# A change to a kernel

A Trainium2 kernel in raw Bass. Each change is traced through the code before it is run; then its result is given, and at the end why.

## The inputs

The reference program's inputs, by name, type and shape:

~~~text
dense_ctx: float32 [2048, 16]
ids: int32 [2048, 32]
tbl_0: float32 [12500, 16]
tbl_1: float32 [1000, 16]
tbl_2: float32 [1250, 16]
tbl_3: float32 [1000, 16]
tbl_4: float32 [1000, 16]
tbl_5: float32 [12500, 16]
tbl_6: float32 [1250, 16]
tbl_7: float32 [125000, 16]
tbl_8: float32 [125000, 16]
tbl_9: float32 [12500, 16]
tbl_10: float32 [12500, 16]
tbl_11: float32 [1000, 16]
tbl_12: float32 [1250, 16]
tbl_13: float32 [125000, 16]
tbl_14: float32 [1250, 16]
tbl_15: float32 [125000, 16]
tbl_16: float32 [1250, 16]
tbl_17: float32 [125000, 16]
tbl_18: float32 [1000, 16]
tbl_19: float32 [1250, 16]
tbl_20: float32 [1250, 16]
tbl_21: float32 [1250, 16]
tbl_22: float32 [1250, 16]
tbl_23: float32 [1000, 16]
tbl_24: float32 [1000, 16]
tbl_25: float32 [1250, 16]
tbl_26: float32 [12500, 16]
tbl_27: float32 [125000, 16]
tbl_28: float32 [12500, 16]
tbl_29: float32 [125000, 16]
tbl_30: float32 [125000, 16]
tbl_31: float32 [125000, 16]
W_top1: float32 [512, 512]
b_top1: float32 [512]
W_top2: float32 [512, 256]
b_top2: float32 [256]
W_top3: float32 [256, 1]
~~~

## The kernel

This version passes the check below. Lines that stand in the diff are not repeated here, as marked.

~~~python
from contextlib import ExitStack
import concourse.bass as bass
from concourse import mybir
P = 128
B, F, D = 2048, 32, 16
N_DENSE, H1, H2 = 16, 512, 256
N_PAIRS = F * (F - 1) // 2
TILES = B // P
HALF_TILES = TILES // 2
WRAP = F // 2
# ... lines 11 to 19 stand in the diff
I32 = mybir.dt.int32
ALU = mybir.AluOpType
ACT = mybir.ActivationFunctionType
# ... lines 23 to 38 stand in the diff
    for k in range(1, F // 2 + 1):
        for i in range(F if k < F // 2 else F // 2):
            a, b = sorted((FIELDS[i], FIELDS[(i + k) % F]))
            rows.append(a * (2 * F - a - 1) // 2 + b - a - 1)
    return rows + list(range(N_PAIRS, N_PAIRS + N_DENSE))
def dlrm_tower(nc, dense, ids, small_ids, ids_dram, w1_rows, tables, w1, b1, w2, b2, w3, out):
    with ExitStack() as ctx:
        def sb(name, shape, dt=F32):
            return ctx.enter_context(nc.sbuf_tensor(name, shape, dt))
        def sem(name):
# ... lines 49 to 59 stand in the diff
        last_onehot = sb("last_onehot", [ROWS, 2, 2, B], BF16)
        looked_up = sb("looked_up", [P, B], BF16)
        add_parts = sb("add_parts", [P, 2 * D], BF16)
        prod = sb("prod", [P, CHUNKS, P * D])
        ids_int = prod[:, 0:2, :].bitcast(I32)
# ... lines 65 to 73 stand in the diff
        w3_sb = sb("w3_sb", [P, H2 // P])
        b1_sb = sb("b1_sb", [P, H1 // P])
        b2_sb = sb("b2_sb", [P, H2 // P])
        rows_sb = sb("rows_sb", [P, CHUNKS], I32)
        ident = sb("ident", [P, P])
        bank = ctx.enter_context(nc.psum_tensor("bank", [P, 8, 512], F32))
        Z_BANK, H1_BANK, H2_BANK, Y_BANK = 0, 2, 4, 6
        LOOK_BANK, SMALL_BANK = 2, 6
        ids_loaded = sem("ids_loaded")
        rows_loaded = sem("rows_loaded")
        w1_loaded = sem("w1_loaded")
        w_loaded = sem("w_loaded")
        dense_loaded = [sem(f"dense_loaded{i}") for i in range(2)]
        ident_zeroed = sem("ident_zeroed")
        ident_ready = sem("ident_ready")
# ... lines 89 to 95 stand in the diff
        ids_rows_converted = sem("ids_rows_converted")
        ids_stored = sem("ids_stored")
        first_ids_loaded = [sem(f"first_ids_loaded{i}") for i in range(2)]
        first_ids = sem("first_ids")
        pair_ids_loaded = [sem(f"pair_ids_loaded{i}") for i in range(2)]
        first_part = sem("first_part")
        second_part = sem("second_part")
        rests = sem("rests")
        onehot_made = sem("onehot_made")
        onehot_used = sem("onehot_used")
        squared = sem("squared")
        last_made = sem("last_made")
        looked = sem("looked")
        look_copied = sem("look_copied")
        parts_added = sem("parts_added")
        small_copied = sem("small_copied")
        gathered = [sem(f"gathered{i}") for i in range(HALF_TILES)]
        prod_ready = sem("prod_ready")
        turned = sem("turned")
        last_prod = sem("last_prod")
        z_last_ready = sem("z_last_ready")
        z_copied = sem("z_copied")
        h1_ready = sem("h1_ready")
        h1_done = sem("h1_done")
        h2_ready = sem("h2_ready")
        h2_done = sem("h2_done")
        y_ready = sem("y_ready")
# ... lines 123 to 137 stand in the diff
            for i in range(2):
                load_table(i, tab_loaded[0])
            for i in range(2):
# ... lines 141 to 153 stand in the diff
            for t in range(2):
                sp.dma_start(z_last[:, t, LAST:P], dense_v[:, t, :]).then_inc(dense_loaded[t], 16)
            sp.dma_start(w2_sb[:], w2.rearrange("(c p) n -> p c n", p=P)).then_inc(w_loaded, 16)
# ... lines 157 to 176 stand in the diff
        def _(pool):
            nc.gpsimd.memset(ident[:], 0.0).then_inc(ident_zeroed, 1)
            pool.wait_ge(ident_zeroed, 1)
# ... lines 180 to 186 stand in the diff
                v = add_parts[:].rearrange("p (t d) -> p t d", t=2)
                nc.gpsimd.affine_select(out=v, in_=v, compare_op=ALU.not_equal, fill=1.0, base=-k * D,
                                        pattern=[[-HALF, 2], [-1, D]], channel_multiplier=1
                                        ).then_inc(add_parts_steps, 1)
            pool.wait_ge(ids_loaded, 16)
            def gather(t):
                s = t % HALF_TILES
                if t >= HALF_TILES:
                    pool.wait_ge(gathered[s], 16 * len(LARGE))
                for pos, f in enumerate(LARGE, WRAP):
                    nc.gpsimd.indirect_dma_start(
                        emb[:, t, pos * D:(pos + 1) * D], None, tables[f],
                        bass.IndirectOffsetOnAxis(ap=idx[:, t, f:f + 1], axis=0)).then_inc(gathered[s], 16)
            for t in range(TILES):
                gather(t)
                if t == 0:
                    pool.wait_ge(rows_loaded, 16)
                    for c in range(CHUNKS):
                        nc.gpsimd.indirect_dma_start(
                            w1_sb[:, c, :], None, w1,
                            bass.IndirectOffsetOnAxis(ap=rows_sb[:, c:c + 1], axis=0)).then_inc(w1_loaded, 16)
        @block.vector
        def _(dve):
            nc.vector.memset(y[:, 1:2], 0.0).then_inc(turned, CHUNKS - 1)
# ... lines 211 to 223 stand in the diff
                nc.vector.tensor_tensor(t, t, parts[:, slot, :, :, 0:D], ALU.subtract).then_inc(rests, 1)
            def third_part(q, slot):
# ... lines 226 to 256 stand in the diff
                e = emb[:, bass.ds(t, 1), 0:F * D].to_broadcast([P, ks, F * D])
                w = emb[:, bass.ds(t, 1), k0 * D:(k0 + F) * D].to_broadcast([P, ks, F * D])
                shifted = bass.AP(tensor=w.tensor, offset=w.offset, ap=[w.ap[0], [D, ks], w.ap[2]])
                return nc.vector.tensor_tensor(
                    prod[:, c, 0:ks * F * D].rearrange("p (k x) -> p k x", k=ks), e, shifted, ALU.mult)
            with dve.Fori(0, 2) as half:
                dve.wait_ge(small_copied, 2 * PAIRS - 1 + half)
                for s in range(HALF_TILES):
                    t = half * HALF_TILES + s
                    dve.wait_ge(gathered[s], (half + 1) * 16 * len(LARGE))
                    products(t, CHUNKS - 1)
                    half_way = (CHUNK - 1) * F * D
                    nc.vector.tensor_tensor(prod[:, CHUNKS - 1, half_way:LAST * D],
                                            emb[:, bass.ds(t, 1), 0:F * D // 2].rearrange("p a x -> p (a x)"),
                                            emb[:, bass.ds(t, 1), F * D // 2:F * D].rearrange("p a x -> p (a x)"),
                                            ALU.mult).then_inc(last_prod, 1)
                    dve.wait_ge(turned, 3 * t + 1)
                    products(t, 0).then_inc(prod_ready, 1)
                    dve.wait_ge(last_prod, t + 1)
                    nc.vector.tensor_reduce(z_last[:, s % 2, 0:LAST],
                                            prod[:, CHUNKS - 1, 0:LAST * D].rearrange("p (a d) -> p a d", d=D),
                                            AX.X, ALU.add).then_inc(z_last_ready, 1)
                    dve.wait_ge(turned, 3 * t + 2)
                    products(t, 1).then_inc(prod_ready, 1)
                    dve.wait_ge(turned, 3 * t + 3)
                    products(t, 2).then_inc(prod_ready, 1)
                    dve.wait_ge(z_last_ready, t + 1)
        @block.tensor
        def _(pe):
            def sum_chunk(t, s, c):
                pe.wait_ge(prod_ready, 3 * t + c + 1)
                v = prod[:, c, :].rearrange("p (a d) -> p d a", d=D)
                for d in range(D):
                    mm = nc.tensor.matmul(bank[:, Z_BANK + s % 2, c * P:(c + 1) * P], v[:, d, :], ident[:],
                                          start=(d == 0), stop=(d == D - 1), is_transpose=True)
                mm.then_inc(turned, 1)
            def turn_last(t, s):
                pe.wait_ge(z_last_ready, t + 1)
                pe.wait_ge(dense_loaded[s % 2], (t - s % 2) * 8 + 16)
# ... lines 296 to 361 stand in the diff
                    for t in range(HALF_TILES):
                        mm = nc.tensor.matmul(bank[:, SMALL_BANK + h, t * 2 * D:(t + 1) * 2 * D],
                                              looked_up[:, bass.ts(h * HALF_TILES + t, P)], add_parts[:],
                                              start=True, stop=True)
# ... lines 366 to 443 stand in the diff
                    for k in (0, F * D):
                        c = nc.scalar.copy(
# ... lines 446 to 451 stand in the diff
            act.wait_ge(rests, 1)
# ... lines 453 to 482 stand in the diff
    from concourse.bass_utils import run_bass_kernel_spmd
    nc = bacc.Bacc("TRN2", target_bir_lowering=False, num_devices=1)
    arrays = {}
    def given(name, a):
        a = np.ascontiguousarray(a)
        arrays[name] = a
        return nc.dram_tensor(name, a.shape, mybir.dt.from_np(a.dtype), kind="ExternalInput").ap()
    rows = np.array(mlp_input_rows(), np.int32).reshape(CHUNKS, P).T
    tables = [given(f"tbl_{f}", inputs[f"tbl_{f}"]) for f in range(F)]
    assert [inputs[f"tbl_{f}"].shape[0] for f in range(F)] == VOCABS
    small_ids = np.asarray(inputs["ids"]).T[SMALL]
    args = dict(small_ids=given("small_ids", small_ids), dense=given("dense", inputs["dense_ctx"]), ids=given("ids", inputs["ids"]),
                w1_rows=given("w1_rows", rows), tables=tables)
    for short, name in (("w1", "W_top1"), ("w2", "W_top2")):
        args[short] = given(short, inputs[name])
    for short, name in (("b1", "b_top1"), ("b2", "b_top2"), ("w3", "W_top3")):
        args[short] = given(short, np.asarray(inputs[name]).reshape(-1, P).T)
    args["ids_dram"] = nc.dram_tensor("ids_half_dram", (PAIRS, 2 * B), F16, kind="Internal").ap()
    out = nc.dram_tensor("y_out", (B, 1), F32, kind="ExternalOutput").ap()
    dlrm_tower(nc, out=out, **args)
    r = run_bass_kernel_spmd(nc, [arrays], core_ids=[0])
    return r.results[0]["y_out"]
~~~

## The check

Each version is built for the chip and then run in the instruction-level simulator with its race detector on. The run must end, and the outputs must be finite and agree with the reference within bounds. A version can fail by a data race, a semaphore race, a deadlock, NaN or inf, wrong values, a read of memory that it has not written, or a refusal by the build. The simulator fills memory that was never written with NaN and refuses most reads of bytes that still belong to an earlier tile. The race detector takes semaphore waits and drains, with what follows from them, as order. Queue order serves between TensorE's matmuls and transposes, except in the row-tile case below; on another engine it does not order a compute instruction's write after an earlier compute instruction's read, whatever the distance. It also counts as data races, when nothing orders them, two engines on one PSUM bank and 32-partition quadrant, reads included; two matmuls from different row tiles of one tiling mode into one bank and quadrant; and two Pool instructions in which different Q7 cores both read or both write the same 16 partitions, the cores being counted from each operand's start partition. A wait on an engine's compute instruction covers its earlier compute instructions. Most reads of SBUF or PSUM bytes last written under another tensor's name are refused, padding included.

## Change 1, to the kernel above

~~~diff
--- before.py
+++ after.py
@@ -11,9 +11,6 @@
 CHUNK = P // F
 CHUNKS = (N_PAIRS + N_DENSE) // P
 LAST = N_PAIRS - (CHUNKS - 1) * P
-GROUP = 2
-GROUPS = TILES // GROUP
-GB = GROUP * P
 F32 = mybir.dt.float32
 BF16 = mybir.dt.bfloat16
 F16 = mybir.dt.float16
@@ -23,16 +20,17 @@
 AX = mybir.AxisListType
 VOCABS = [12500, 1000, 1250, 1000, 1000, 12500, 1250, 125000, 125000, 12500, 12500, 1000, 1250, 125000, 1250, 125000,
           1250, 125000, 1000, 1250, 1250, 1250, 1250, 1000, 1000, 1250, 12500, 125000, 12500, 125000, 125000, 125000]
-SMALL = sorted(sorted(range(F), key=lambda f: VOCABS[f])[:WRAP], key=lambda f: -VOCABS[f])
+SMALL = [f for f in range(F) if VOCABS[f] == 1250] + [f for f in range(F) if VOCABS[f] == 1000][:6]
 LARGE = [f for f in range(F) if f not in SMALL]
 FIELDS = SMALL + LARGE
-SLICES = 10
-ROWS = max(VOCABS[f] for f in SMALL) // SLICES
-SHORT = sum(VOCABS[f] < ROWS * SLICES for f in SMALL)
+ROWS = 125
 PAIRS = len(SMALL) // 2
 PARTS = 3
 HALF = 64
-OWN = SLICES - 1
+SLICES = [VOCABS[SMALL[2 * q]] // ROWS for q in range(PAIRS)]
+OWN = [n - 1 for n in SLICES]
+MOST = max(SLICES)
+LONG = SLICES.count(MOST)
 RING = 3
 def mlp_input_rows():
     rows = []
@@ -49,11 +47,11 @@
             return ctx.enter_context(nc.semaphore(name))
         emb = sb("emb", [P, TILES, (F + WRAP) * D])
         idx = sb("idx", [P, TILES, F], I32)
-        tab = sb("tab", [ROWS, 2 * PAIRS, SLICES, D])
-        parts = sb("parts", [ROWS, 2, 2, SLICES, HALF], BF16)
-        row_of = sb("row_of", [ROWS, SLICES])
-        row_of_int = sb("row_of_int", [ROWS, SLICES], I32)
-        minus_row = sb("minus_row", [ROWS, 1])
+        tab = sb("tab", [ROWS, 2 * PAIRS, MOST, D])
+        parts = sb("parts", [ROWS, 2, 2, MOST, HALF], BF16)
+        row_of_int = sb("row_of_int", [ROWS, 2, MOST], I32)
+        row_of = sb("row_of", [ROWS, 2, MOST])
+        minus_row = sb("minus_row", [ROWS, 2])
         one = sb("one", [ROWS, 1])
         ids_half = sb("ids_half", [P, 2, 2, B], F16)
         onehot = sb("onehot", [ROWS, RING, 2, B], BF16)
@@ -65,9 +63,9 @@
         ids_rows = prod[0:2 * PAIRS, 2, :].bitcast(I32)
         ids_rows_half = prod[0:2 * PAIRS, 3, 0:B // 2].bitcast(F16)
         z_last = sb("z_last", [P, 2, P])
-        zT = sb("zT", [P, 2, CHUNKS, GB])
-        h1T = sb("h1T", [P, H1 // P, GB])
-        h2T = sb("h2T", [P, H2 // P, GB])
+        zT = sb("zT", [P, 2, CHUNKS, P])
+        h1T = sb("h1T", [P, H1 // P, P])
+        h2T = sb("h2T", [P, H2 // P, P])
         y = sb("y", [1, B])
         w1_sb = sb("w1_sb", [P, CHUNKS, H1])
         w2_sb = sb("w2_sb", [P, H1 // P, H2])
@@ -89,7 +87,6 @@
         row_of_made = sem("row_of_made")
         rows_ready = sem("rows_ready")
         add_parts_steps = sem("add_parts_steps")
-        tab_cleared = sem("tab_cleared")
         parts_cleared = sem("parts_cleared")
         tab_loaded = [sem(f"tab_loaded{i}") for i in range(2)]
         ids_rows_loaded = sem("ids_rows_loaded")
@@ -123,15 +120,19 @@
         y_copied = sem("y_copied")
         stored = sem("stored")
         dense_v = dense.rearrange("(t p) m -> p t m", p=P)
+        def own_before(q):
+            return OWN[0] * q if not isinstance(q, int) else sum(OWN[:q])
         def tile_turned(t):
             return (CHUNKS - 1) * (t + 2)
+        def ring_place(q, c):
+            return (c + (sum(OWN[LONG:q]) if isinstance(q, int) and q > LONG else 0)) % RING
         block = ctx.enter_context(nc.Block())
         @block.sync
         def _(sp):
             def load_table(i, loaded):
-                rows = VOCABS[SMALL[i]] // SLICES
-                sp.dma_start(tab[0:rows, i, :, :].rearrange("p c d -> p (c d)"),
-                             tables[SMALL[i]].rearrange("(p c) d -> p (c d)", c=SLICES)).then_inc(loaded, 16)
+                n = SLICES[i // 2]
+                sp.dma_start(tab[:, i, 0:n, :].rearrange("p c d -> p (c d)"),
+                             tables[SMALL[i]].rearrange("(p c) d -> p (c d)", c=n)).then_inc(loaded, 16)
             def load_pair_ids(q, slot):
                 sp.dma_start(ids_half[:, slot, :, :].rearrange("p i b -> p (i b)"),
                              ids_dram[bass.ds(q, 1), :].to_broadcast([P, 2 * B])).then_inc(pair_ids_loaded[slot], 16)
@@ -141,13 +142,10 @@
                 sp.dma_start(ids_int[:, i, :], small_ids[i:i + 1, :].to_broadcast([P, B])
                              ).then_inc(first_ids_loaded[i], 16)
             sp.dma_start(ids_rows, small_ids).then_inc(ids_rows_loaded, 16)
-            for i in range(2, 2 * PAIRS - SHORT):
+            for i in range(2, 2 * PAIRS):
                 load_table(i, tab_loaded[1])
             sp.wait_ge(ids_rows_converted, 1)
             sp.dma_start(ids_dram.rearrange("q (i b) -> (q i) b", i=2), ids_rows_half).then_inc(ids_stored, 16)
-            sp.wait_ge(tab_cleared, 1)
-            for i in range(2 * PAIRS - SHORT, 2 * PAIRS):
-                load_table(i, tab_loaded[1])
             sp.wait_ge(ids_stored, 16)
             load_pair_ids(1, 1)
             sp.dma_start(rows_sb[:], w1_rows).then_inc(rows_loaded, 16)
@@ -157,20 +155,23 @@
             sp.dma_start(w3_sb[:], w3).then_inc(w_loaded, 16)
             sp.dma_start(b1_sb[:], b1).then_inc(w_loaded, 16)
             sp.dma_start(b2_sb[:], b2).then_inc(w_loaded, 16)
-            with sp.Fori(1, PAIRS // 2) as j:
+            def next_pair_ids(q, slot):
+                sp.wait_ge(onehot_made, 2 * own_before(q - 1))
+                sp.nop(nofuse=True)
+                sp.wait_ge(last_made, 2 * (q - 1))
+                sp.nop(nofuse=True)
+                load_pair_ids(q, slot)
+            with sp.Fori(1, LONG // 2 + 1) as j:
                 for slot in range(2):
-                    q = 2 * j + slot
-                    sp.wait_ge(onehot_made, 2 * OWN * (q - 1))
-                    sp.nop(nofuse=True)
-                    sp.wait_ge(last_made, 2 * (q - 1))
-                    sp.nop(nofuse=True)
-                    load_pair_ids(q, slot)
+                    next_pair_ids(2 * j + slot, slot)
+            for q in range(LONG + 1, PAIRS):
+                next_pair_ids(q, q % 2)
             with sp.Fori(1, TILES // 2) as j:
                 for s in range(2):
                     sp.wait_ge(turned, tile_turned(2 * j + s - 2))
                     sp.dma_start(z_last[:, s, LAST:P], dense_v[:, bass.ds(2 * j + s, 1), :]
                                  ).then_inc(dense_loaded[s], 16)
-            sp.wait_ge(y_copied, GROUPS)
+            sp.wait_ge(y_copied, TILES)
             sp.dma_start(out.rearrange("b o -> o b"), y[:]).then_inc(stored, 16)
             sp.wait_ge(stored, 16)
         @block.gpsimd
@@ -180,7 +181,9 @@
             nc.gpsimd.affine_select(out=ident[:], in_=ident[:], compare_op=ALU.not_equal, fill=1.0, base=0,
                                     pattern=[[-1, P]], channel_multiplier=1).then_inc(ident_ready, 1)
             nc.gpsimd.memset(one[:], 1.0)
-            nc.gpsimd.iota(row_of_int[:], pattern=[[1, SLICES]], base=0, channel_multiplier=SLICES).then_inc(row_of_made, 1)
+            for k, n in enumerate((SLICES[0], SLICES[-1])):
+                nc.gpsimd.iota(row_of_int[:, k, :], pattern=[[1, MOST]], base=0, channel_multiplier=n
+                               ).then_inc(row_of_made, 1)
             nc.gpsimd.memset(add_parts[:], 0.0).then_inc(add_parts_steps, 1)
             for k in range(PARTS):
                 pool.wait_ge(add_parts_steps, k + 1)
@@ -211,13 +214,12 @@
             nc.vector.memset(y[:, 2:3], 0.0).then_inc(z_copied, 2)
             nc.vector.memset(y[:, 3:4], 0.0).then_inc(h1_done, 2)
             nc.vector.memset(y[:, 4:5], 0.0).then_inc(onehot_used, RING)
-            short = 2 * PAIRS - SHORT
-            nc.vector.memset(tab[P - 32:ROWS, short:, :, :], 0.0).then_inc(tab_cleared, 1)
             nc.vector.memset(parts[:, :, :, :, PARTS * D:], 0.0).then_inc(parts_cleared, 1)
-            dve.wait_ge(row_of_made, 1)
+            dve.wait_ge(row_of_made, 2)
             nc.vector.tensor_copy(row_of[:], row_of_int[:]).then_inc(rows_ready, 1)
-            nc.vector.tensor_scalar(minus_row[:], row_of_int[:, OWN:SLICES], -1.0, None, ALU.mult
-                                    ).then_inc(rows_ready, 1)
+            for k, n in enumerate((SLICES[0], SLICES[-1])):
+                nc.vector.tensor_scalar(minus_row[:, k:k + 1], row_of_int[:, k, n - 1:n], -1.0, None, ALU.mult
+                                        ).then_inc(rows_ready, 1)
             def rest_after_first(q, slot):
                 dve.wait_ge(first_part, q + 1)
                 t = tab[:, bass.ds(2 * q, 2), :, :]
@@ -226,31 +228,39 @@
                 dve.wait_ge(second_part, q + 1)
                 nc.vector.tensor_tensor(parts[:, slot, :, :, 2 * D:3 * D], tab[:, bass.ds(2 * q, 2), :, :],
                                         parts[:, slot, :, :, D:2 * D], ALU.subtract).then_inc(rests, 1)
-            def onehots(q, slot, prefetch):
-                for c in range(OWN):
-                    dve.wait_ge(onehot_used, OWN * q + c + 1)
+            def onehot_of(q, slot, c, i, n):
+                long = 0 if n == MOST else 1
+                nc.vector.tensor_scalar(onehot[:, ring_place(q, c), i, :], ids_half[0:ROWS, slot, i, :],
+                                        row_of[:, long, c:c + 1], None, ALU.is_equal).then_inc(onehot_made, 1)
+            def onehots(q, slot, n, start=0):
+                more = not isinstance(q, int) or q < PAIRS - 1
+                for c in range(start, n - 1):
+                    dve.wait_ge(onehot_used, own_before(q) + c + 1)
                     for i in range(2):
-                        nc.vector.tensor_scalar(onehot[:, c % RING, i, :], ids_half[0:ROWS, slot, i, :],
-                                                row_of[:, c:c + 1], None, ALU.is_equal).then_inc(onehot_made, 1)
-                    if prefetch and c == OWN // 2:
+                        onehot_of(q, slot, c, i, n)
+                    if more and c == n // 2 - 1:
                         rest_after_first(q + 1, 1 - slot)
-                    if prefetch and c == OWN - 1:
+                    if more and c == n - 2:
                         third_part(q + 1, 1 - slot)
             rest_after_first(0, 0)
             for i in range(2):
                 dve.wait_ge(first_ids_loaded[i], 16)
                 nc.vector.tensor_copy(ids_half[:, 0, i, :], ids_int[:, i, :]).then_inc(first_ids, 1)
-            third_part(0, 0)
-            dve.wait_ge(rows_ready, 2)
-            dve.wait_ge(first_ids, 2)
-            onehots(0, 0, True)
-            with dve.Fori(0, PAIRS // 2 - 1) as j:
+                if i == 0:
+                    third_part(0, 0)
+                    dve.wait_ge(rows_ready, 3)
+                dve.wait_ge(first_ids, i + 1)
+                for c in range(RING):
+                    onehot_of(0, 0, c, i, SLICES[0])
+            onehots(0, 0, SLICES[0], start=RING)
+            with dve.Fori(0, (LONG - 1) // 2) as j:
                 dve.wait_ge(pair_ids_loaded[1], 16 * j + 16)
-                onehots(2 * j + 1, 1, True)
+                onehots(2 * j + 1, 1, MOST)
                 dve.wait_ge(pair_ids_loaded[0], 16 * j + 16)
-                onehots(2 * j + 2, 0, True)
-            dve.wait_ge(pair_ids_loaded[1], 16 * (PAIRS // 2))
-            onehots(PAIRS - 1, 1, False)
+                onehots(2 * j + 2, 0, MOST)
+            for q in range(LONG, PAIRS):
+                dve.wait_ge(pair_ids_loaded[q % 2], 16 * ((q + 1) // 2))
+                onehots(q, q % 2, SLICES[q])
             def products(t, c):
                 k0 = 1 + c * CHUNK
                 ks = CHUNK if c < CHUNKS - 1 else CHUNK - 1
@@ -296,66 +306,68 @@
                 c = CHUNKS - 1
                 nc.tensor.matmul(bank[:, Z_BANK + s % 2, c * P:(c + 1) * P], z_last[:, s % 2, :], ident[:],
                                  start=True, stop=True, is_transpose=True)
-            def layer1(g, half, n):
-                pe.wait_ge(h1_done, 4 * g + n + 1)
+            def layer1(t, place, n):
+                pe.wait_ge(h1_done, 4 * t + n + 1)
                 for c in range(CHUNKS):
-                    mm = nc.tensor.matmul(bank[:, H1_BANK + n % 2, 0:GB], w1_sb[:, c, n * P:(n + 1) * P],
-                                          zT[:, half, c, :], start=(c == 0), stop=(c == CHUNKS - 1))
+                    mm = nc.tensor.matmul(bank[:, H1_BANK + n % 2, 0:P], w1_sb[:, c, n * P:(n + 1) * P],
+                                          zT[:, place, c, :], start=(c == 0), stop=(c == CHUNKS - 1))
                 mm.then_inc(h1_ready, 1)
-            def layer2(g, m):
+            def layer2(t, m):
                 if m == 0:
-                    pe.wait_ge(h1_done, 4 * g + 4 + 2)
+                    pe.wait_ge(h1_done, 4 * t + 4 + 2)
                 for c in range(H1 // P):
-                    mm = nc.tensor.matmul(bank[:, H2_BANK + m, 0:GB], w2_sb[:, c, m * P:(m + 1) * P],
+                    mm = nc.tensor.matmul(bank[:, H2_BANK + m, 0:P], w2_sb[:, c, m * P:(m + 1) * P],
                                           h1T[:, c, :], start=(c == 0), stop=(c == H1 // P - 1))
                 mm.then_inc(h2_ready, 1)
-            def layer3(g):
-                pe.wait_ge(h2_done, 2 * g + 2)
+            def layer3(t):
+                pe.wait_ge(h2_done, 2 * t + 2)
                 for c in range(H2 // P):
-                    mm = nc.tensor.matmul(bank[0:1, Y_BANK, 0:GB], w3_sb[:, c:c + 1],
+                    mm = nc.tensor.matmul(bank[0:1, Y_BANK, 0:P], w3_sb[:, c:c + 1],
                                           h2T[:, c, :], start=(c == 0), stop=(c == H2 // P - 1))
                 mm.then_inc(y_ready, 1)
-            def group(g, half, mlp):
-                prev = 1 - half
-                t = 2 * g
+            def tile(t, place):
+                mlp = not isinstance(t, int) or t > 0
                 pe.wait_ge(z_copied, t + 1)
-                sum_chunk(t, 0, 0)
+                sum_chunk(t, place, 0)
                 if mlp:
                     pe.wait_ge(z_copied, t + 2)
-                    layer1(g - 1, prev, 0)
-                turn_last(t, 0)
-                sum_chunk(t, 0, 1)
+                    layer1(t - 1, 1 - place, 0)
+                    layer1(t - 1, 1 - place, 1)
+                turn_last(t, place)
                 if mlp:
-                    layer1(g - 1, prev, 1)
-                sum_chunk(t, 0, 2)
+                    layer1(t - 1, 1 - place, 2)
+                    layer1(t - 1, 1 - place, 3)
+                sum_chunk(t, place, 1)
                 if mlp:
-                    layer1(g - 1, prev, 2)
-                pe.wait_ge(z_copied, t + 2)
-                sum_chunk(t + 1, 1, 0)
+                    layer2(t - 1, 0)
+                    layer2(t - 1, 1)
+                sum_chunk(t, place, 2)
                 if mlp:
-                    layer1(g - 1, prev, 3)
-                turn_last(t + 1, 1)
-                sum_chunk(t + 1, 1, 1)
-                if mlp:
-                    layer2(g - 1, 0)
-                    layer2(g - 1, 1)
-                sum_chunk(t + 1, 1, 2)
-                if mlp:
-                    layer3(g - 1)
-            def look_up(q, slot):
+                    layer3(t - 1)
+            def look_up(q, slot, n):
                 pe.wait_ge(rests, 2 * q + 2)
-                for c in range(SLICES):
-                    if c < OWN:
-                        pe.wait_ge(onehot_made, 2 * (OWN * q + c) + 2)
+                for c in range(n):
+                    if c == n - 1:
+                        pe.wait_ge(last_made, 2 * q + 2)
+                    elif isinstance(q, int) and q == 0 and c < RING:
+                        pe.wait_ge(onehot_made, RING + c + 1)
                     else:
-                        pe.wait_ge(last_made, 2 * q + 2)
-                    for g in range(4):
-                        for i in range(2):
-                            hot = onehot[:, c % RING, i, :] if c < OWN else last_onehot[:, slot, i, :]
-                            mm = nc.tensor.matmul(bank[i * HALF:(i + 1) * HALF, LOOK_BANK + g, :],
-                                                  parts[:, slot, i, c, :], hot[:, g * 512:(g + 1) * 512],
-                                                  start=(c == 0), stop=(c == SLICES - 1))
-                    mm.then_inc(onehot_used if c < OWN else looked, 1)
+                        pe.wait_ge(onehot_made, 2 * (own_before(q) + c) + 2)
+                    for h in range(2):
+                        if c == 0 and (not isinstance(q, int) or q > 0):
+                            pe.wait_ge(look_copied, 2 * q - 1 + h)
+                        for g in (2 * h, 2 * h + 1):
+                            for i in range(2):
+                                hot = onehot[:, ring_place(q, c), i, :] if c < n - 1 else last_onehot[:, slot, i, :]
+                                mm = nc.tensor.matmul(bank[i * HALF:(i + 1) * HALF, LOOK_BANK + g, :],
+                                                      parts[:, slot, i, c, :], hot[:, g * 512:(g + 1) * 512],
+                                                      start=(c == 0), stop=(c == n - 1))
+                        if c == n - 1:
+                            mm.then_inc(looked, 1)
+                        elif h == 1:
+                            mm.then_inc(onehot_used, 1)
+                    if c == 1 and (not isinstance(q, int) or q > 0):
+                        whole(q - 1)
             def whole(q):
                 for h in range(2):
                     pe.wait_ge(look_copied, 2 * q + 1 + h)
@@ -366,78 +378,66 @@
                     mm.then_inc(parts_added, 1)
             pe.wait_ge(parts_cleared, 1)
             pe.wait_ge(add_parts_steps, 1 + PARTS)
-            with pe.Fori(0, PAIRS // 2) as j:
-                for slot in range(2):
-                    look_up(2 * j + slot, slot)
-                    whole(2 * j + slot)
+            look_up(0, 0, SLICES[0])
+            with pe.Fori(0, (LONG - 1) // 2) as j:
+                look_up(2 * j + 1, 1, MOST)
+                look_up(2 * j + 2, 0, MOST)
+            for q in range(LONG, PAIRS):
+                look_up(q, q % 2, SLICES[q])
+            whole(PAIRS - 1)
             pe.wait_ge(ident_ready, 1)
-            group(0, 0, False)
+            tile(0, 0)
             pe.wait_ge(w1_loaded, 16 * CHUNKS)
             pe.wait_ge(w_loaded, 64)
-            with pe.Fori(0, GROUPS // 2 - 1) as j:
-                group(2 * j + 1, 1, True)
-                group(2 * j + 2, 0, True)
-            group(GROUPS - 1, 1, True)
+            with pe.Fori(0, TILES // 2 - 1) as j:
+                tile(2 * j + 1, 1)
+                tile(2 * j + 2, 0)
+            tile(TILES - 1, 1)
             pe.wait_ge(z_copied, TILES + 2)
-            for n in range(4):
-                layer1(GROUPS - 1, 1, n)
-            for m in range(2):
-                layer2(GROUPS - 1, m)
-            layer3(GROUPS - 1)
+            for n in range(H1 // P):
+                layer1(TILES - 1, 1, n)
+            for m in range(H2 // P):
+                layer2(TILES - 1, m)
+            layer3(TILES - 1)
         @block.scalar
         def _(act):
-            def copy_z(t, half, s):
+            def copy_z(t, place):
                 act.wait_ge(turned, tile_turned(t))
-                nc.scalar.copy(zT[:, half, :, s * P:(s + 1) * P],
-                               bank[:, Z_BANK + s, :].rearrange("p (c b) -> p c b", c=CHUNKS)
+                nc.scalar.copy(zT[:, place, :, :],
+                               bank[:, Z_BANK + place, :].rearrange("p (c b) -> p c b", c=CHUNKS)
                                ).then_inc(z_copied, 1)
-            def relu1(g, n):
-                act.wait_ge(h1_ready, 4 * g + n + 1)
-                nc.scalar.activation(h1T[:, n, :], bank[:, H1_BANK + n % 2, 0:GB], ACT.Relu,
+            def relu1(t, n):
+                act.wait_ge(h1_ready, 4 * t + n + 1)
+                nc.scalar.activation(h1T[:, n, :], bank[:, H1_BANK + n % 2, 0:P], ACT.Relu,
                                      bias=b1_sb[:, n:n + 1]).then_inc(h1_done, 1)
-            def relu2(g, m):
-                act.wait_ge(h2_ready, 2 * g + m + 1)
-                nc.scalar.activation(h2T[:, m, :], bank[:, H2_BANK + m, 0:GB], ACT.Relu,
+            def relu2(t, m):
+                act.wait_ge(h2_ready, 2 * t + m + 1)
+                nc.scalar.activation(h2T[:, m, :], bank[:, H2_BANK + m, 0:P], ACT.Relu,
                                      bias=b2_sb[:, m:m + 1]).then_inc(h2_done, 1)
-            def copy_y(g):
-                act.wait_ge(y_ready, g + 1)
-                nc.scalar.copy(y[0:1, bass.ts(g, GB)], bank[0:1, Y_BANK, 0:GB]).then_inc(y_copied, 1)
-            def group(g, half):
-                relu1(g - 1, 0)
-                relu1(g - 1, 1)
-                copy_z(2 * g, half, 0)
-                relu1(g - 1, 2)
-                relu1(g - 1, 3)
-                relu2(g - 1, 0)
-                relu2(g - 1, 1)
-                copy_z(2 * g + 1, half, 1)
-                copy_y(g - 1)
+            def copy_y(t):
+                act.wait_ge(y_ready, t + 1)
+                act.nop(nofuse=True)
+                nc.scalar.copy(y[0:1, bass.ts(t, P)], bank[0:1, Y_BANK, 0:P]).then_inc(y_copied, 1)
+            def tile(t, place):
+                for n in range(H1 // P):
+                    relu1(t - 1, n)
+                for m in range(H2 // P):
+                    relu2(t - 1, m)
+                copy_z(t, place)
+                copy_y(t - 1)
             def first(q, slot):
                 nc.scalar.copy(parts[:, slot, :, :, 0:D], tab[:, bass.ds(2 * q, 2), :, :]).then_inc(first_part, 1)
             def second(q, slot):
                 nc.scalar.copy(parts[:, slot, :, :, D:2 * D], tab[:, bass.ds(2 * q, 2), :, :]
                                ).then_inc(second_part, 1)
-            def square(q, slot, i):
+            def square(q, slot, i, long):
                 nc.scalar.activation(last_onehot[:, slot, i, :], ids_half[0:ROWS, slot, i, :], ACT.Square,
-                                     bias=minus_row[:]).then_inc(squared, 1)
+                                     bias=minus_row[:, long:long + 1]).then_inc(squared, 1)
             def last_hot(q, slot, i):
                 act.wait_ge(squared, 2 * q + i + 1)
                 nc.scalar.activation(last_onehot[:, slot, i, :], last_onehot[:, slot, i, :], ACT.Relu,
                                      bias=one[:], scale=-1.0).then_inc(last_made, 1)
-            def pair(q, slot, ids_count):
-                if ids_count is not None:
-                    first(q + 1, 1 - slot)
-                    act.wait_ge(pair_ids_loaded[1 - slot], ids_count)
-                    square(q + 1, 1 - slot, 0)
-                    square(q + 1, 1 - slot, 1)
-                    last_hot(q + 1, 1 - slot, 0)
-                    act.wait_ge(rests, 2 * q + 3)
-                    last_hot(q + 1, 1 - slot, 1)
-                    second(q + 1, 1 - slot)
-                act.wait_ge(looked, q + 1)
-                for h in range(2):
-                    nc.scalar.copy(looked_up[:, h * B // 2:(h + 1) * B // 2].rearrange("p (g b) -> p g b", g=2),
-                                   bank[:, LOOK_BANK + 2 * h:LOOK_BANK + 2 * h + 2, :]).then_inc(look_copied, 1)
+            def small_to_emb(q):
                 for h in range(2):
                     act.wait_ge(parts_added, 2 * q + h + 1)
                     act.nop(nofuse=True)
@@ -446,6 +446,24 @@
                             emb[:, h * HALF_TILES:(h + 1) * HALF_TILES, bass.ds(2 * D * q + k, 2 * D)],
                             bank[:, SMALL_BANK + h, 0:HALF_TILES * 2 * D].rearrange("p (t x) -> p t x", t=HALF_TILES))
                     c.then_inc(small_copied, 1)
+            def ahead(q, slot, ids_count, long):
+                first(q, slot)
+                act.wait_ge(pair_ids_loaded[slot], ids_count)
+                square(q, slot, 0, long)
+                square(q, slot, 1, long)
+                last_hot(q, slot, 0)
+                act.wait_ge(rests, 2 * q + 1)
+                last_hot(q, slot, 1)
+                second(q, slot)
+            def copy_looked(q):
+                for h in range(2):
+                    act.wait_ge(looked, 2 * q + h + 1)
+                    nc.scalar.copy(looked_up[:, h * B // 2:(h + 1) * B // 2].rearrange("p (g b) -> p g b", g=2),
+                                   bank[:, LOOK_BANK + 2 * h:LOOK_BANK + 2 * h + 2, :]).then_inc(look_copied, 1)
+            def pair(q, slot, ids_count, long):
+                ahead(q + 1, 1 - slot, ids_count, long)
+                small_to_emb(q - 1)
+                copy_looked(q)
             act.dma_start(idx[:], ids.rearrange("(t p) f -> p t f", p=P)).then_inc(ids_loaded, 16)
             act.wait_ge(tab_loaded[0], 32)
             first(0, 0)
@@ -453,30 +471,41 @@
             second(0, 0)
             act.wait_ge(ids_rows_loaded, 16)
             nc.scalar.copy(ids_rows_half, ids_rows).then_inc(ids_rows_converted, 1)
-            act.wait_ge(rows_ready, 2)
-            act.wait_ge(first_ids, 2)
-            square(0, 0, 0)
-            square(0, 0, 1)
+            act.wait_ge(rows_ready, 3)
+            for i in range(2):
+                act.wait_ge(first_ids, i + 1)
+                square(0, 0, i, 0)
+            act.wait_ge(tab_loaded[1], 16 * (2 * PAIRS - 2))
+            first(1, 1)
             last_hot(0, 0, 0)
+            act.wait_ge(rests, 3)
             last_hot(0, 0, 1)
-            act.wait_ge(tab_loaded[1], 16 * (2 * PAIRS - 2))
-            pair(0, 0, 16)
-            with act.Fori(0, PAIRS // 2 - 1) as j:
-                pair(2 * j + 1, 1, 16 * j + 16)
-                pair(2 * j + 2, 0, 16 * j + 32)
-            pair(PAIRS - 1, 1, None)
+            second(1, 1)
+            act.wait_ge(pair_ids_loaded[1], 16)
+            square(1, 1, 0, 0)
+            square(1, 1, 1, 0)
+            last_hot(1, 1, 0)
+            last_hot(1, 1, 1)
+            copy_looked(0)
+            with act.Fori(0, LONG // 2 - 1) as j:
+                pair(2 * j + 1, 1, 16 * j + 16, 0)
+                pair(2 * j + 2, 0, 16 * j + 32, 0)
+            for q in range(LONG - 2 + LONG % 2, PAIRS - 1):
+                pair(q, q % 2, 16 * ((q + 2) // 2), 0 if q + 1 < LONG else 1)
+            small_to_emb(PAIRS - 2)
+            copy_looked(PAIRS - 1)
+            small_to_emb(PAIRS - 1)
             act.wait_ge(w_loaded, 64)
-            copy_z(0, 0, 0)
-            copy_z(1, 0, 1)
-            with act.Fori(0, GROUPS // 2 - 1) as j:
-                group(2 * j + 1, 1)
-                group(2 * j + 2, 0)
-            group(GROUPS - 1, 1)
-            for n in range(4):
-                relu1(GROUPS - 1, n)
-            for m in range(2):
-                relu2(GROUPS - 1, m)
-            copy_y(GROUPS - 1)
+            copy_z(0, 0)
+            with act.Fori(0, TILES // 2 - 1) as j:
+                tile(2 * j + 1, 1)
+                tile(2 * j + 2, 0)
+            tile(TILES - 1, 1)
+            for n in range(H1 // P):
+                relu1(TILES - 1, n)
+            for m in range(H2 // P):
+                relu2(TILES - 1, m)
+            copy_y(TILES - 1)
 def kernel(**inputs):
     import numpy as np
     import concourse.bacc as bacc
~~~

### Trace

1. The diff, hunk by hunk.
 - Constants: GROUP/GROUPS/GB go; SMALL is chosen by exact vocabulary; ROWS = 125; SLICES and OWN become lists; MOST and LONG are new.
 - Buffers: `row_of`, `row_of_int`, `minus_row`, `zT`, `h1T`, `h2T` are reshaped, and `tab` and `parts` now take MOST for their slices; semaphore `tab_cleared` is removed.
 - SP: `own_before`, `ring_place`, `load_table` over `0:n` slices, table loads without the clear, pair id loads split into loop plus tail, `y_copied` wait.
 - Pool: two iotas. DVE: table memset removed, two `minus_row` columns, new one-hot prologue and pair loops.
 - PE: `tile` replaces `group`; `look_up` waits per half; `whole` moves into the next `look_up`.
 - ACT: `pair` is split into `ahead`, `small_to_emb`, `copy_looked`; new prologue, loop and tail.

2. Constants. Vocabulary 1250 occurs at fields 2, 6, 12, 14, 16, 19, 20, 21, 22, 25: ten. The first six fields of 1000 are 1, 3, 4, 11, 18, 23. SMALL has 16 entries and PAIRS = 8. SLICES = [10]*5 + [8]*3, OWN = [9]*5 + [7]*3, MOST = 10, LONG = 5. 1250/10 and 1000/8 are both 125, so each `load_table` view fits.

3. SP id loads. `sp.Fori(1, LONG // 2 + 1)` has j = 1, 2: q = 2, 3, 4, 5. The tail gives 6, 7. Slot 1 reaches 16, 32, 48, 64 for q = 1, 3, 5, 7; slot 0 reaches 16, 32, 48 for q = 2, 4, 6. `own_before(q - 1)` is 9, 18, 27, 36 in the loop, then 45 and 52. These match the sums of OWN. DVE runs pairs 1 to 4 in `dve.Fori(0, 2)`, waiting for 16, 16, 32, 32, then pairs 5, 6, 7 for 48, 48, 64. This closes.

4. Could the one-hot ring overwrite a slot in use? `onehot_used` starts at RING = 3 from the memset. The wait for `own_before(q) + c + 1` then requires the use three places back to be done. 9q and 45 are multiples of 3, so places start at 0 through q = 5; q = 6 adds 7 and q = 7 adds 14. In the prologue i = 0 takes `onehot_made` to 3 and i = 1 to 6; PE waits for `RING + c + 1` = 4, 5, 6, then 2*3 + 2 = 8 at c = 3. This closes.

5. Constants for the last slice: `row_of_made` reaches 2, and `rows_ready` reaches 3 through one copy and two `minus_row` writes; ACT waits for 3. `one` is written on Pool before the first iota, and the wait on the iota covers earlier Pool instructions. This closes.

6. PE pair sequence: `look_up(0)`, then `pe.Fori(0, 2)` gives pairs 1 to 4, then 5, 6, 7. At c = 0 it waits for `look_copied` of `2 * q - 1 + h`; at c = 1 it calls `whole(q - 1)`, whose wait is `2 * q + 1 + h` for its own q. So PE expects `copy_looked` once for every pair.

7. ACT pair sequence. Does it visit every pair? The prologue prepares pairs 0 and 1 and calls `copy_looked(0)`. `act.Fori(0, LONG // 2 - 1)` is `Fori(0, 1)`: one trip, j = 0, calling `pair(1, 1, 16, 0)` and `pair(2, 0, 32, 0)`. These prepare pairs 2 and 3 and copy pairs 1 and 2. The tail is `range(LONG - 2 + LONG % 2, PAIRS - 1)` = range(5 - 2 + 1, 7) = 4, 5, 6. Pair 3 is absent. Therefore `ahead(4, 0, ...)`, `small_to_emb(2)` and `copy_looked(3)` are never issued.

8. What follows on ACT. After `copy_looked(2)` the next call is `pair(4, 0, 48, 1)`, so `ahead(5, 1, 48, 1)` starts with `first(5, 1)`. It writes `parts[:, 1, :, :, 0:D]` with no wait of its own. Slot 1 then holds pair 3, which PE reads in `look_up(3, 1, MOST)` as `parts[:, slot, i, c, :]`. Normally `first(q + 1)` follows `copy_looked(q - 1)`, whose waits on `looked` cover the PE reads of that slot. Here the last such wait was `looked` at 2*2 + 2 = 6, which covers pairs 0 to 2 only.

9. Is there an order in the other direction? `look_up(3)` waits for `rests` at 8, `look_copied` at 5 and 6, and its one-hots. Those copies precede `first(5, 1)` on ACT, so the waits do not cover it. `look_copied` = 5 releases half 0 of `look_up(3)` while ACT is still copying half 1 of pair 2; `first(5, 1)` follows directly. PE's remaining slices c = 1 to 9 still read slot 1, columns 0:D included. Neither side is ordered against the other: a data race on `parts`.

10. Same instruction, its source: `first` reads `tab[:, bass.ds(2 * q, 2), :, :]`, all 10 slices, but tables 10 to 15 are loaded only into `0:8`, and the memset on `tab` has gone. Slices 8 and 9 of tables 10 and 11 hold fill when `first(5, 1)` reads them. `look_up(5)` with n = 8 never multiplies those slices, so this need not reach the output, yet it is an unwritten read in its own right.

11. Does the run end? `first(5, 1)` is the fifth `first`, so `first_part` = 5 falsely releases `rest_after_first(4, 0)`. DVE then makes pair 3's remaining one-hots; `onehot_made` reaches 72, SP loads ids for q = 5, and `pair_ids_loaded[1]` reaches 48. ACT issues two squares, bringing `squared` to 8 + 2 = 10. `last_hot(5, 1, 0)` waits for 2*5 + 0 + 1 = 11. ACT stops there. DVE waits in `third_part(4, 0)` for `second_part` at 5 with only four issued, and PE waits in `look_up(4)` for `look_copied` at 7 with 6. All are stuck for ever.

12. The tile half, briefly. `tile` runs 0, then 1 to 14 in `Fori(0, 7)`, then 15. `layer1` waits for `h1_done` at 4t + n + 1 against the preset of 2, which requires the relu of the same bank two places back. `y_copied` reaches 16 = TILES. No fault shows there, and it is never reached.

13. Ranking. The skipped pair 3 is certain from the constants. Its first effect is `first(5, 1)` overwriting slot 1 while PE's pair 3 reads are unordered with it; that comes before the stall at `last_hot(5, 1, 0)`, which is the sure later end. The unwritten `tab` slices are read by the same instruction and are the nearest rival. The forecast is a data race, with a hang behind it if the race were not reported during the run.

Verdict before the run: it fails with a data race (chance of passing: 2 in 100).

### Result

The version read memory that it had not written, or went out of bounds.

~~~text
RuntimeError: Attempt to read data for sbuf tensor tab (id: 8) accessed memory that's partially uninitialized
~~~

## Trying a fix

Step 10 found this read: tensor `tab` is partly unwritten because slices 8 and 9 of tables 10 to 15 lost their memset. DVE's loop also reads pair 5 at full width, so the slices need filling. Step 7's absent pair 3 needs a tail starting at 3.

~~~diff
--- before.py
+++ after.py
@@ -215,4 +215,5 @@
             nc.vector.memset(y[:, 3:4], 0.0).then_inc(h1_done, 2)
             nc.vector.memset(y[:, 4:5], 0.0).then_inc(onehot_used, RING)
+            nc.vector.memset(tab[:, 2 * LONG:, SLICES[-1]:, :], 0.0)
             nc.vector.memset(parts[:, :, :, :, PARTS * D:], 0.0).then_inc(parts_cleared, 1)
             dve.wait_ge(row_of_made, 2)
@@ -491,5 +492,5 @@
                 pair(2 * j + 1, 1, 16 * j + 16, 0)
                 pair(2 * j + 2, 0, 16 * j + 32, 0)
-            for q in range(LONG - 2 + LONG % 2, PAIRS - 1):
+            for q in range(LONG - 1 - LONG % 2, PAIRS - 1):
                 pair(q, q % 2, 16 * ((q + 2) // 2), 0 if q + 1 < LONG else 1)
             small_to_emb(PAIRS - 2)
~~~

The memset touches only bytes that no table load writes, so it needs no order against the DMAs. ACT and DVE wait for `rows_ready` at 3, which covers it before either reads pair 5. The tail becomes 3, 4, 5, 6, with id counts 32, 48, 48, 64, matching slots and constants; `small_copied` reaches 16. The remaining risk is the tile half and later pairs, which have not yet run; their counts close on paper. Chance of passing: 87 in 100.

The patched version passed the check.

The run confirms the two hunks together, and neither was tested alone; the patched version was not run on a chip. The memset gives the read defined bytes, and the new range issues pair 3, so the patch cures both faults. It adds no wait and costs one DVE memset. In the cause, "lost their memset" tells only part: the old memset covered partitions 96 and up, and below them the loads filled slices 8 and 9, where the new loads of tables 10 to 15 stop at slice 7.

## Why change 1 failed

The rule comes from the check: most reads of memory never written are refused, this copy's read of `tab` too, whether or not the value reaches the output.

In the original kernel, every table filled all ten slices of the partitions it used, and the memset with SP's wait covered the missing rows.

On a chip this read alone would do no harm. Skipping pair 3 is different: each pair that PE waits for must be issued on ACT, or the code shows a stall on a chip too (not run).

The trace in hindsight. Step 10 had the reported fault, but step 13 ranked it below the race: "Its first effect is `first(5, 1)` overwriting slot 1". The same instruction reads `tab[:, bass.ds(2 * q, 2), :, :]` and writes `parts`, and slices 8 and 9 of that read are unwritten on every schedule. The race needs that write as one of its two accesses.

Step 11 names the wrong stop for PE. `look_up(4)` first meets `pe.wait_ge(rests, 2 * q + 2)`, which is 10, while `rests` reaches only 9: 8 for pairs 0 to 3 and one from the falsely released `rest_after_first(4, 0)`. The `look_copied` wait of 7 lies behind it. By the code the hang stands, as does the skipped pair 3 of step 7; the patched version removes the skip. The race of steps 8 and 9 was not reported by a run. Step 9 also stretches it too far with "c = 1 to 9": DVE makes pair 3's one-hots from c = 5 on only after `rest_after_first(4, 0)` has waited for the fifth `first_part`, so PE's reads from c = 5 on are ordered after `first(5, 1)`. Only the reads of c = 0 to 4 are unordered with it.

To carry over. When a change loads fewer slices of a buffer for some tables, check every full-width read of that buffer against the slices loaded. Where one instruction both reads unwritten bytes and writes in a race, rank the read first if the other engine's access has not been issued by then.
